# A change to a kernel

A Trainium2 kernel in Tile. Each change is traced through the code before it is run; then its result is given, and at the end why.

## The inputs

From the reference program:

~~~python
kernel_name = 'mk_perceiver_d2_seqx_r2_13f1aa'
~~~

The reference program's inputs, by name, type and shape:

~~~text
x: float32 [16, 64, 512]
ctx_1024: float32 [16, 1601, 512]
mask_Bx1xSxS2_bk1: bool [16, 1, 64, 1601]
L0_xattn_w_sim: float32 [1536]
L0_xattn_b_sim: float32 [1]
L0_xattn_W_qv: float32 [2048, 512]
L0_xattn_b_qv: float32 [512]
L0_attn_Wq: float32 [512, 512]
L0_attn_bq: float32 [512]
L0_attn_Wk: float32 [512, 512]
L0_attn_bk: float32 [512]
L0_attn_Wv: float32 [512, 512]
L0_attn_bv: float32 [512]
L0_attn_Wo: float32 [512, 512]
L0_attn_bo: float32 [512]
L0_ffn_router_w: float32 [512, 8]
L0_ffn_router_b: float32 [8]
L0_ffn_routed_w1: float32 [8, 512, 256]
L0_ffn_routed_w3: float32 [8, 512, 256]
L0_ffn_routed_w2: float32 [8, 256, 512]
L0_ffn_shared_w1: float32 [2, 512, 256]
L0_ffn_shared_w3: float32 [2, 512, 256]
L0_ffn_shared_w2: float32 [2, 256, 512]
L1_xattn_Wq: float32 [512, 512]
L1_xattn_bq: float32 [512]
L1_xattn_Wk: float32 [512, 512]
L1_xattn_bk: float32 [512]
L1_xattn_Wv: float32 [512, 512]
L1_xattn_bv: float32 [512]
L1_xattn_Wo: float32 [512, 512]
L1_xattn_bo: float32 [512]
L1_attn_Wq: float32 [512, 512]
L1_attn_Wk: float32 [512, 512]
L1_attn_Wv: float32 [512, 512]
L1_attn_lq1: float32 [16]
L1_attn_lq2: float32 [16]
L1_attn_lk1: float32 [16]
L1_attn_lk2: float32 [16]
L1_attn_Wo: float32 [512, 512]
L1_attn_bo: float32 [512]
L1_attn_ln1_g: float32 [512]
L1_attn_ln1_b: float32 [512]
L1_attn_ln2_g: float32 [512]
L1_attn_ln2_b: float32 [512]
L1_attn_W1: float32 [2048, 512]
L1_attn_b1: float32 [2048]
L1_attn_W2: float32 [512, 2048]
L1_attn_b2: float32 [512]
L1_ffn_w1: float32 [2048, 512]
L1_ffn_conv_w: float32 [2048, 1, 3]
L1_ffn_conv_b: float32 [2048]
L1_ffn_w2: float32 [512, 2048]
~~~

## The kernel

This version passes the check below. Parts that the changes do not touch are left out, as marked.

~~~python
import math
from contextlib import ExitStack
import concourse.bass as bass
import concourse.tile as tile
from concourse import mybir
from concourse.bass import ds, ts
from concourse.masks import make_identity
from concourse._compat import with_exitstack
F32 = mybir.dt.float32
U8 = mybir.dt.uint8
U32 = mybir.dt.uint32
BF16 = mybir.dt.bfloat16
AF = mybir.ActivationFunctionType
ALU = mybir.AluOpType
AX = mybir.AxisListType
PSUM = bass.MemoryType.PSUM
P = 128
B, S, D, S2 = 16, 64, 512, 1601
NT = B * S // P
NH = 2
TH = NT // NH
NC = D // P
KT = [(k * P, min(P, S2 - k * P)) for k in range((S2 + P - 1) // P)]
KN = [(n * 512, min(512, S2 - n * 512)) for n in range((S2 + 511) // 512)]
NEXP, NSH, FFE = 8, 2, 256
FF = 2048
NF = FF // P
HX, HDX = 16, 32
# ... lines 29 to 35 left out
for _name, _w in (
    ("sim_w1", NC), ("sim_w2", NC), ("sim_w3", NC), ("a0_bq", NC), ("a0_bk", NC),
    ("x1_bq", NC), ("x1_bk", NC), ("x1_bv", NC), ("ln1_g", NC), ("ln1_b", NC),
    ("ln2_g", NC), ("ln2_b", NC), ("b1", NF), ("conv_b", NF), ("conv_w", 3 * NF),
# ... lines 40 to 43 left out
_ROWS = {n: i for i, n in enumerate(("b_qv", "a0_bv", "a0_bo", "x1_bo", "a1_bo", "a1_b2"))}
# ... lines 45 to 47 left out
def load_unit(g, src, pool=None):
    w = (pool or g.wpool).tile([P, NC, 512], F32, tag="w", name="w")
    g.nc.sync.dma_start(out=w, in_=src.rearrange("(c p) n -> p c n", p=P))
    return w
def load_row(g, pool, name):
    r = pool.tile([P, D], F32, tag="row_" + name, name="row_" + name, bufs=1)
    i = _ROWS[name]
    g.nc.sync.dma_start(out=r, in_=g.rows[i : i + 1, :].to_broadcast([P, D]))
    return r
def col(g, name, i):
    at, n = _COLS[name]
    return g.cols[:, at + i : at + i + 1]
def mm(g, tag="mm"):
    return g.ps.tile([P, 512], F32, tag=tag, name="ps_" + tag, bufs=g.psbufs[tag])
def evac(g, out, in_):
    g.turn ^= 1
    if g.turn:
        g.nc.scalar.copy(out, in_)
# ... lines 66 to 75 left out
def ln_stats(g, pool, tiles):
    nc = g.nc
    n = len(tiles)
    mv = pool.tile([P, n, 2], F32, tag=f"ln_mv{n}", name="ln_mv")
    for i, t in enumerate(tiles):
        st = pool.tile([P, 6], F32, tag="ln_st", name="ln_st")
        nc.vector.bn_stats(st, t)
        nc.vector.bn_aggr(mv[:, i, :], st)
    return mv, rstd_of(g, pool, mv[:, :, 1], n)
def ln_apply(g, out, in_, stats, i):
    mv, r = stats
    g.nc.vector.tensor_scalar(
        out, in_, mv[:, i, 0:1], r[:, i : i + 1], ALU.subtract, ALU.mult
    )
def transpose4(g, src):
    pt = mm(g, tag="tp").rearrange("p (c x) -> p c x", c=NC)
# ... lines 92 to 94 left out
def norm_half(g, small, upool, tpool, h, keep=False):
    stats = ln_stats(g, small, [g.x[t] for t in range(h * TH, (h + 1) * TH)])
    uT = tpool.tile([P, NC, 512], F32, tag="uT", name="uT")
# ... lines 98 to 104 left out
def mm_k(g, out, lhs, rhs, n=NC):
    for c in range(n):
        g.nc.tensor.matmul(out, lhsT=lhs(c), rhs=rhs(c), start=(c == 0), stop=(c == n - 1))
# ... lines 108 to 112 left out
    nc.scalar.activation(p, p, AF.Exp, bias=negm, accum_out=rs)
    nc.vector.reciprocal(rs, rs)
    return negm, rs
def load_ctx_T(g, pool, b, n):
    k0, w = KN[n]
# ... lines 118 to 123 left out
def transpose_keys(g, pool, p, ns=None, out_of=None):
    out = []
    for n in range(len(KN)) if ns is None else ns:
        k0, w = KN[n]
        pt = mm(g, tag="tp").rearrange("p (c x) -> p c x", c=4)
        blocks = (w + P - 1) // P
        tag = "pT" if blocks > 1 else "pT_tail"
        pT = pool.tile([P, blocks, P], F32, tag=tag, name="pT", bufs=None if blocks > 1 else 2)
        for j in range(blocks):
            kw = min(P, w - j * P)
            g.nc.tensor.transpose(pt[:kw, j, :], p[:, k0 + j * P : k0 + j * P + kw], g.ident)
            out.append(pT[:kw, j, :])
        kw = min(P, w)
        (out_of or (lambda o, i: evac(g, o, i)))(pT[:kw, :blocks, :], pt[:kw, :blocks, :])
    return out
def residual(g, small, t, ps, row, tag="res", bufs=None):
# ... lines 140 to 142 left out
def l0_xattn(g, d):
    nc, tc = g.nc, g.tc
    with ExitStack() as es:
        pool = lambda n, k, **kw: es.enter_context(tc.tile_pool(name=n, bufs=k, **kw))
        kpool = pool("x0_k", 6)
        upool = pool("x0_u", TH + 2)
        tpool = pool("x0_t", 2)
        small = pool("x0_small", 4)
        ppool = pool("x0_p", 2)
        ptpool = pool("x0_pt", 4)
        fpool = pool("x0_f", 2)
        spool = pool("x0_s", 1)
        one = pool("x0_one", 1)
# ... lines 156 to 191 left out
        def attended(t, p, rs, mcol):
            pT = transpose_keys(g, ptpool, p)
            po = mm(g, tag="acc")
            for n, (k0, w) in enumerate(KN):
                kb = (w + P - 1) // P
                kw = min(P, w)
# ... lines 198 to 235 left out
        def output(t, hq, bsel):
            eT = encT[t // TH][:, :, ts(t % TH, P)]
            qT = fpool.tile([P, NC, P], F32, tag="hqT", name="hqT")
# ... lines 239 to 248 left out
            po = mm(g, tag="acc")
# ... lines 250 to 259 left out
        for t in range(NT + 2):
            if t > 1:
                output(t - 2, *atts.pop(t - 2))
            if t < NT:
                if t % TH == 0:
                    us, uT = norm_half(g, small, upool, tpool, t // TH)
# ... lines 266 to 282 left out
def l0_attn(g, d):
    nc, tc = g.nc, g.tc
    with ExitStack() as es:
        pool = lambda n, k, **kw: es.enter_context(tc.tile_pool(name=n, bufs=k, **kw))
        tpool = pool("a0_t", 2)
        upool = pool("a0_u", 3)
        small = pool("a0_small", 4)
        vpool = pool("a0_v", TH + 2)
        spool = pool("a0_s", 3)
        one = pool("a0_one", 1)
        wq, wk = g.a0_w
        wv = load_unit(g, d["a0_Wv"])
# ... lines 295 to 298 left out
        nc.gpsimd.affine_select(
            out=causal, in_=causal, compare_op=ALU.is_ge, fill=-1e30, base=0,
            pattern=[[-1, P]], channel_multiplier=1,
# ... lines 302 to 307 left out
        for h in range(NH):
            _, uT = norm_half(g, small, upool, tpool, h)
            qT = tpool.tile([P, NC, 512], F32, tag="qT", name="qT")
            kT = tpool.tile([P, NC, 512], F32, tag="kT", name="kT")
# ... lines 312 to 320 left out
            vs = []
# ... lines 322 to 327 left out
            ps_, os_ = [], []
# ... lines 329 to 338 left out
            for i, (p, rs) in enumerate(ps_):
                pt = mm(g, tag="tp")
                nc.tensor.transpose(pt[:, :P], p, g.ident)
                pT = spool.tile([P, P], F32, tag="pT", name="pT")
                nc.scalar.copy(pT, pt[:, :P])
                po = mm(g, tag="acc")
# ... lines 345 to 354 left out
def run(steps, n=None):
    while n is None or n > 0:
        if next(steps, steps) is steps:
            return
        n = n and n - 1
def l0_ffn(g, d):
    nc, tc = g.nc, g.tc
    g.wk, g.wv = g.wkv(0), g.wkv(1)
    for w, n in ((g.wk, "k"), (g.wv, "v")):
        nc.sync.dma_start(out=w, in_=d["x1_W" + n].rearrange("(c p) n -> p c n", p=P))
    with ExitStack() as es:
        pool = lambda n, k, **kw: es.enter_context(tc.tile_pool(name=n, bufs=k, **kw))
        upool = pool("f0_u", NT)
        tpool = pool("f0_t", 2)
        w2pool = pool("f0_w2", 2)
        spool = pool("f0_s", 3)
        one = pool("f0_one", 1)
        small = pool("f0_small", 2)
        rpool = pool("f0_r", 4)
        NB = 2 * NT + NEXP - 1
# ... lines 375 to 377 left out
        before = one.tile([P, NEXP, NEXP], F32, tag="before", name="before")
# ... lines 379 to 383 left out
        nc.gpsimd.affine_select(
            out=earlier, in_=earlier, compare_op=ALU.is_ge, fill=1.0, base=0,
            pattern=[[-1, P]], channel_multiplier=1,
# ... lines 387 to 396 left out
        for h in range(NH):
            u, uT = norm_half(g, small, upool, tpool, h)
# ... lines 399 to 401 left out
            pl = ps[:, : TH * NEXP].rearrange("p (t e) -> p t e", t=TH)
# ... lines 403 to 420 left out
        pr = mm(g, tag="tp")
# ... lines 422 to 433 left out
        first = one.tile([P, NEXP], F32, tag="first", name="first")
# ... lines 435 to 452 left out
        rows = one.tile([P, NB], U32, tag="rows", name="rows")
# ... lines 454 to 492 left out
        for e in range(NEXP, NEXP + NSH):
# ... lines 494 to 498 left out
            w2 = w2pool.tile([P, FFE // P, D], F32, tag="w2", name="w2")
            nc.sync.dma_start(out=w2, in_=d["e_w2"][e].rearrange("(c p) n -> p c n", p=P))
            for h in range(NH):
                hT = spool.tile([P, FFE // P, 512], F32, tag="hT", name="hT")
                for f in range(FFE // P):
                    ps1 = mm(g)
                    mm_k(g, ps1, lambda c: w13[:, 0, c, ts(f, P)], lambda c: uTs[h][:, c, :])
                    ps3 = mm(g)
                    mm_k(g, ps3, lambda c: w13[:, 1, c, ts(f, P)], lambda c: uTs[h][:, c, :])
                    si = spool.tile([P, 512], F32, tag="si", name="si")
                    nc.scalar.activation(si, ps1, AF.Silu)
                    nc.vector.tensor_tensor(hT[:, f, :], si, ps3, ALU.mult)
                for i in range(TH):
                    t = h * TH + i
                    po = mm(g, tag="acc")
                    mm_k(
                        g, po, lambda c: hT[:, c, ts(i, P)], lambda c: w2[:, c, :],
                        n=FFE // P,
                    )
                    nc.vector.tensor_tensor(g.x[t], po, g.x[t], ALU.add)
# ... lines 519 to 524 left out
        for s in range(NB):
            xs = rpool.tile([P, D], F32, tag="xs", name="xs")
            nc.sync.dma_start(out=xs, in_=g.dispatched[ts(s, P), :])
            ws = []
            for k, v in enumerate(views):
                w = rpool.tile([P, 1024], F32, tag=f"we{k}", name="we")
                nc.gpsimd.indirect_dma_start(
                    out=w, out_offset=None, in_=v,
                    in_offset=bass.IndirectOffsetOnAxis(ap=rows[:, s : s + 1], axis=0),
                    bounds_check=(NEXP + NSH) * P - 1,
                )
                ws.append(w)
            pt = mm(g, tag="tp").rearrange("p (c x) -> p c x", c=NC)
            xv = xs.rearrange("t (p c) -> t p c", c=NC)
            for c in range(NC):
                nc.tensor.transpose(pt[:, c, :], xv[:, :, c], g.ident)
            xT = rpool.tile([P, NC, P], F32, tag="xT", name="xT")
            nc.scalar.copy(xT, pt)
            p13 = mm(g).rearrange("p (k f x) -> p k f x", k=2, f=NF2)
            for k in range(2):
                wv = ws[k].rearrange("p (c q f) -> p c q f", c=NC, f=NF2)
                for f in range(NF2):
                    mm_k(g, p13[:, k, f, :], lambda c: wv[:, c, :, f], lambda c: xT[:, c, :])
            si = rpool.tile([P, NF2, P], F32, tag="sib", name="sib")
            nc.scalar.activation(si, p13[:, 0], AF.Silu)
            hT = rpool.tile([P, NF2, P], F32, tag="hTb", name="hTb")
            nc.vector.tensor_tensor(hT, si, p13[:, 1], ALU.mult)
            po = mm(g, tag="acc")
            w2 = ws[2].rearrange("p (c n) -> p c n", c=NF2)
            mm_k(g, po, lambda c: hT[:, c, :], lambda c: w2[:, c, :], n=NF2)
            y = rpool.tile([P, D], F32, tag="yb", name="yb")
            nc.vector.tensor_copy(y, po)
            nc.sync.dma_start(out=g.worked[ts(s, P), :], in_=y)
        for t in range(NT):
            for k in range(2):
                y = rpool.tile([P, D], F32, tag="xs", name="y")
                nc.gpsimd.indirect_dma_start(
                    out=y, out_offset=None, in_=g.worked,
                    in_offset=bass.IndirectOffsetOnAxis(ap=to[:, k, t : t + 1], axis=0),
                    bounds_check=NB * P - 1,
                )
# ... lines 566 to 572 stand in the diff
    NP = HX // 2
    with ExitStack() as es:
# ... lines 575 to 605 stand in the diff
        nc.vector.tensor_tensor(lprod, lq[:, :, 0, :], lq[:, :, 1, :], ALU.mult)
        nc.vector.tensor_reduce(lam, lprod, AX.X, ALU.add)
        nc.scalar.activation(lam, lam, AF.Exp)
        nc.vector.scalar_tensor_tensor(
            lam[:, 0:1], lam[:, 0:1], LAMBDA_INIT, lam[:, 1:2], ALU.add, ALU.subtract
        )
        identb = one.tile([P, P], BF16, tag="identb", name="identb")
        nc.vector.tensor_copy(identb, g.ident)
        zero = one.tile([P, 1], F32, tag="zero", name="zero")
        nc.gpsimd.memset(zero, 0.0)
        def load_cols(src, half):
            w = wpool.tile([P, NC, 256], F32, tag="w", name="w")
            nc.sync.dma_start(
                out=w, in_=src[:, ts(half, 256)].rearrange("(c p) n -> p c n", p=P)
            )
            return w
        def load_rows(src):
            w = wpool.tile([P, 2, 512], F32, tag="w", name="w")
            nc.sync.dma_start(out=w, in_=src.rearrange("(c p) n -> p c n", p=P))
            return w
        def mm_halves(ps, lhs, src):
# ... lines 627 to 667 stand in the diff
            for f in range(NC):
# ... lines 669 to 675 stand in the diff
            )
            qTs[t] = qT
        def prepare(b, qT):
            mk = mpool.tile([P, S2], U8, tag="mk", name="mk")
            for j in range(2):
                nc.sync.dma_start(out=mk[ts(j, S), :], in_=g.mask[b])
            nc.vector.tensor_scalar(mk, mk, 0.0, None, ALU.is_equal)
            qbd = spool.tile([P, NC, 2, S], F32, tag="qbd", name="qbd", bufs=2)
            for j in range(2):
                nc.vector.tensor_scalar(
                    qbd[:, :, j, :], qT[:, :, ts(b % 2, S)], parity[:, j : j + 1], None, ALU.mult
                )
            return mk, qbd
        def scores(b, f, ns, ps_, mk, qbd):
            banks = [(n, j, mm(g)) for n in ns for j in range(2)]
            for n, j, bank in reversed(banks):
                nc.tensor.matmul(
                    bank[:, : KC[n][1]],
                    lhsT=qbd[ts(j, 2 * HDX), f].rearrange("p j s -> p (j s)"),
                    rhs=kTs[b, f, n][ts(j, 2 * HDX), :],
                    start=True, stop=True,
                )
            for n, j, bank in banks:
                k0, w = KC[n]
                nc.vector.copy_predicated(
                    ps_[j][:, k0 : k0 + w], mk[:, k0 : k0 + w], bank[:, :w]
                )
        def attend(b, f, pTs, po):
            for k in reversed(range(len(KT))):
# ... lines 705 to 728 stand in the diff
                otile[t] = spool.tile([P, NC, P], F32, tag="oT", name="oT")
            oT = otile[t]
            nc.vector.tensor_tensor(
                oT[:, :, ts(hb, S)],
                po[:, : NC * S].rearrange("p (f s) -> p f s", f=NC), rb, ALU.mult,
# ... lines 734 to 739 stand in the diff
            )
            py = mm(g, tag="acc")
            mm_halves(py, lambda c: oT[:, c, :], d["x1_Wo"])
            residual(g, apool, t, py, x1bo, "hid", 2)
            otile.pop(t)
        CH = 2
        def products(q, k, out, n):
            kv = k.rearrange("p (j d) -> p j d", d=16).unsqueeze(1).to_broadcast([P, CH, 32, 16])
            for i in range(n // CH):
                pr = prod.tile([P, CH, 32, 16], F32, tag="prod", name="prod")
                qv = q[:, ts(i, CH), :]
                nc.vector.tensor_tensor(pr, qv.unsqueeze(2).to_broadcast([P, CH, 32, 16]), kv, ALU.mult)
                nc.vector.tensor_reduce(
                    out[:, ts(i, CH * 32)], pr.rearrange("p i j d -> p (i j) d"), AX.X, ALU.add
                )
                yield
        def norm_T(src, gname, bname):
            z = apool.tile([P, D], F32, tag="z", name="z")
            ln_apply(g, z, src, ln_stats(g, small, [src]), 0)
            yield
            pt = transpose4(g, z)
            dst = apool.tile([P, NC, P], F32, tag="hT", name="hT", bufs=2)
            for c in range(NC):
                nc.scalar.activation(
                    dst[:, c, :], pt[:, c, :], AF.Identity,
                    scale=col(g, gname, c), bias=col(g, bname, c),
                )
            return dst
# ... lines 768 to 773 stand in the diff
            qkv = []
            for n, s in (("q", float(DA) ** -0.5), ("k", 1.0), ("v", 1.0)):
                ps = mm(g)
                mm_halves(ps, lambda c: hT[:, c, :], d["a1_W" + n])
                o = apool.tile([P, D], F32, tag="qkv" + n, name="qkv")
                nc.scalar.activation(o, ps, AF.Copy, scale=s)
                qkv.append(o)
                yield
            q, k, v = qkv
            att = apool.tile([P, 32, 32], F32, tag="att", name="att")
            raw = att.rearrange("p i j -> p (i j)")
            yield from products(q.rearrange("p (i d) -> p i d", d=16), k, raw, 32)
            nan = apool.tile([P, 32 * 32], U8, tag="nan", name="nan")
            nc.vector.tensor_tensor(nan, raw, raw, ALU.not_equal)
            nc.vector.tensor_scalar(raw, raw, FMAX, -FMAX, ALU.min, ALU.max)
            nc.vector.copy_predicated(raw, nan, zero.to_broadcast([P, 32 * 32]))
            yield
            m = small.tile([P, 32], F32, tag="am", name="am")
            nc.vector.tensor_reduce(m, att, AX.X, ALU.max)
            nc.vector.tensor_tensor(
                att, att, m.unsqueeze(2).to_broadcast([P, 32, 32]), ALU.subtract
            )
            nc.scalar.activation(att, att, AF.Exp)
            yield
            nc.vector.tensor_reduce(m, att, AX.X, ALU.add)
            nc.vector.reciprocal(m, m)
            nc.vector.tensor_scalar(m[:, HA:], m[:, HA:], lam[:, 0:1], None, ALU.mult)
            for c in range(2):
                hs = slice(c * HA, (c + 1) * HA)
                nc.gpsimd.tensor_tensor(
                    att[:, hs, hs], att[:, hs, hs],
                    m[:, hs].unsqueeze(2).to_broadcast([P, HA, HA]), ALU.mult,
                )
            a2 = att[:, :HA, :HA]
            nc.vector.tensor_tensor(a2, a2, att[:, HA:, HA:], ALU.subtract)
            yield
            o = apool.tile([P, D], F32, tag="qkvq", name="o")
            yield from products(a2, v, o, HA)
# ... lines 812 to 816 left out
            nc.vector.reciprocal(inv, big)
            nc.vector.tensor_tensor(o3, o3, inv.unsqueeze(2).to_broadcast([P, HA, 32]), ALU.mult)
            sq = apool.tile([P, D], F32, tag="z", name="sq")
            nc.scalar.activation(sq, o, AF.Square)
            yield
# ... lines 822 to 827 left out
            yield
            nc.vector.reciprocal(r, r)
            nc.vector.scalar_tensor_tensor(
                big, big, 2.0**-64 * math.sqrt(32.0), r, ALU.mult, ALU.is_lt
            )
            nc.vector.scalar_tensor_tensor(r, r, 1.0 - LAMBDA_INIT, big, ALU.mult, ALU.mult)
            nc.vector.tensor_tensor(o3, o3, r.unsqueeze(2).to_broadcast([P, HA, 32]), ALU.mult)
            yield
            oT = apool.tile([P, NC, P], F32, tag="hT", name="oT", bufs=2)
            nc.scalar.copy(oT, transpose4(g, o))
            yield
            py = mm(g)
# ... lines 840 to 845 stand in the diff
            nc.gpsimd.tensor_tensor(g.x[t], g.x[t], u, ALU.add)
            po = mm(g, tag="acc")
            for k in range(4):
                ps = mm(g).rearrange("p (f x) -> p f x", f=4)
                hid = apool.tile([P, 4, P], F32, tag="hid", name="hid", bufs=2)
                for f in range(4):
                    if f % 2 == 0:
                        w = load_cols(d["W1T"][:, ts(k, 512)], f // 2)
                    mm_k(g, ps[:, f, :], lambda c: w[:, c, ts(f % 2, P)], lambda c: h2T[:, c, :])
                    nc.scalar.activation(
                        hid[:, f, :], ps[:, f, :], AF.Relu, bias=col(g, "b1", 4 * k + f)
                    )
                yield
                for f in range(4):
                    if f % 2 == 0:
                        w = load_rows(d["W2T"][ds(k * 512 + f * P, 256), :])
                    nc.tensor.matmul(
                        po, lhsT=hid[:, f, :], rhs=w[:, f % 2, :],
                        start=(k + f == 0), stop=(k + f == 6),
                    )
                yield
            nc.vector.tensor_tensor(g.x[t], po, g.x[t], ALU.add)
            yield
            yield from last(t)
        def ternary_weights():
            for n, name in enumerate(("w1T", "w2T")):
                def load(k):
                    src = d[name][:, ts(k // 2, 512)] if n == 0 else d[name][ts(k // 2, 512), :]
                    return load_cols(src, k % 2)
                part = small.tile([P, 8], F32, tag="wpart", name="wpart", bufs=1)
                for k in range(8):
                    nc.vector.tensor_reduce(
                        part[:, k : k + 1], load(k), AX.XY, ALU.add, apply_absolute_value=True
                    )
                    yield
                ps = mm(g, tag="tp")
                nc.tensor.matmul(ps[:, :8], lhsT=g.ones, rhs=part, start=True, stop=True)
                inv, sc = g.tinv[:, n : n + 1], small.tile([P, 1], F32, tag="wsc", name="wsc")
                nc.vector.tensor_reduce(inv, ps[:, :8], AX.X, ALU.add)
                nc.vector.tensor_scalar(inv, inv, 1.0 / (D * FF), EPS, ALU.mult, ALU.max)
                nc.vector.reciprocal(sc, inv)
                yield
                for k in range(8):
                    w = load(k)
                    wb = apool.tile([P, NC, 256], BF16, tag="hT", name="wb", bufs=2)
                    nc.vector.tensor_scalar(w, w, sc, 1.0, ALU.mult, ALU.min)
                    nc.vector.tensor_scalar(w, w, -1.0, MAGIC, ALU.max, ALU.add)
                    nc.vector.tensor_scalar(wb, w, MAGIC, None, ALU.subtract)
                    dst = g.tern[4 * n + k // 2].rearrange("p (c n) -> p c n", c=NC)
                    nc.sync.dma_start(out=dst[:, :, ts(k % 2, 256)], in_=wb)
                    yield
        def scale_of(amax, tag):
# ... lines 898 to 900 left out
            nc.vector.reciprocal(sc, sc)
            nc.vector.tensor_scalar(sc, sc, 127.0, None, ALU.mult)
            nc.vector.reciprocal(inv, sc)
            return sc, inv
        def across(c):
            dg = spool.tile([P, P], F32, tag="dg", name="dg")
            nc.vector.tensor_scalar(dg, g.ident, c, None, ALU.mult)
            pb = mm(g, tag="tp")
            nc.tensor.matmul(pb[:, :P], lhsT=g.ones, rhs=dg, start=True, stop=True)
            r = spool.tile([P, P], F32, tag="across", name="across")
            nc.scalar.copy(r, pb[:, :P])
            return r.unsqueeze(1).to_broadcast([P, 4, P])
# ... lines 913 to 916 left out
        def last(t):
# ... lines 918 to 927 left out
            pt = g.ps.tile([P, NC, P], BF16, tag="tp", name="ps_tq", bufs=g.psbufs["tp"])
            for c in range(NC):
                nc.tensor.transpose(pt[:, c, :], q[:, ts(c, P)], identb)
            uT = apool.tile([P, NC, P], BF16, tag="hT", name="uT", bufs=2)
# ... lines 932 to 936 left out
            for k in range(4):
                w = load_ternary(k)
                ps = mm(g).rearrange("p (f x) -> p f x", f=4)
                for f in range(4):
                    mm_k(g, ps[:, f, :], lambda c: w[:, c, ts(f, P)], lambda c: uT[:, c, :])
                yield
                hs = apool.tile([P, 4, 2, S], F32, tag="hid", name="hs", bufs=2)
# ... lines 944 to 946 left out
                y = prod.tile([P, 4, 2, S], F32, tag="prod", name="y")
                for f in range(4):
                    i = 4 * k + f
                    nc.scalar.activation(
                        y[:, f], hs[:, f], AF.Identity,
                        scale=col(g, "conv_w", 3 * i + 1), bias=col(g, "conv_b", i),
                    )
                yield
                for f in range(4):
                    i = 4 * k + f
                    nc.vector.scalar_tensor_tensor(
                        y[:, f, :, 1:], hs[:, f, :, :-1], col(g, "conv_w", 3 * i), y[:, f, :, 1:],
                        ALU.mult, ALU.add,
                    )
                    nc.vector.scalar_tensor_tensor(
                        y[:, f, :, :-1], hs[:, f, :, 1:], col(g, "conv_w", 3 * i + 2),
                        y[:, f, :, :-1], ALU.mult, ALU.add,
                    )
                yield
                s = apool.tile([P, 4, P], F32, tag=("qkvq", "qkvk", "qkvv", "u2")[k], name="sT")
                nc.scalar.activation(s, y.rearrange("p f b s -> p f (b s)"), AF.Silu)
                sT.append(s)
# ... lines 969 to 972 left out
            yield
            top = small.tile([P, P], F32, tag="top", name="top", bufs=1)
            nc.vector.tensor_reduce(top, big.rearrange("p f t -> p t f"), AX.X, ALU.max)
            yield
            pt = mm(g, tag="tp")
            nc.tensor.transpose(pt[:, :P], top, g.ident)
            amax = small.tile([P, 1], F32, tag="amax", name="amax")
            nc.vector.tensor_reduce(amax, pt[:, :P], AX.X, ALU.max)
            sc, inv = scale_of(amax, "sc2")
            nc.vector.tensor_scalar(inv, inv, g.tinv[:, 1:2], None, ALU.mult)
            yield
            scb = across(sc)
            qT = apool.tile([P, NF, P], BF16, tag="att", name="qT")
            for k in range(4):
                nc.vector.tensor_tensor(sT[k], sT[k], scb, ALU.mult)
                nc.vector.tensor_scalar(
                    qT[:, ts(k, 4), :], sT[k], MAGIC, MAGIC, ALU.add, ALU.subtract
                )
                if k % 2 == 1:
                    yield
            po = mm(g, tag="acc")
            for k in range(4):
                w = load_ternary(4 + k)
                for f in range(4):
                    nc.tensor.matmul(
                        po, lhsT=qT[:, 4 * k + f, :], rhs=w[:, f, :],
                        start=(k + f == 0), stop=(k + f == 6),
                    )
            o = apool.tile([P, D], F32, tag="hid", name="o", bufs=2)
# ... lines 1002 to 1016 stand in the diff
                    nc.gpsimd.memset(p, -1e15)
                    ps_.append(p)
                scores(b, f, (0, 1), ps_, mk, qbd)
                if pending is not None:
                    first = transpose_keys(g, ptpool, pending[2][0], (0, 1), nc.scalar.copy)
                scores(b, f, (2, 3), ps_, mk, qbd)
                if f == 0:
                    sums = small.tile([P, NP], F32, tag="rs8", name="rs8")
                for j, p in enumerate(ps_):
                    negm = small.tile([P, 1], F32, tag="negm", name="negm")
                    nc.vector.tensor_reduce(negm, p, AX.X, ALU.max, negate=True)
                    nc.scalar.activation(
                        p, p, AF.Exp, bias=negm, accum_out=sums[:, 2 * f + j : 2 * f + j + 1]
                    )
                if pending is not None:
                    pTs = [
                        first + transpose_keys(g, ptpool, pending[2][0], (2, 3), nc.scalar.copy),
                        transpose_keys(g, ptpool, pending[2][1], None, nc.scalar.copy),
                    ]
# ... lines 1036 to 1057 stand in the diff
                    load_ctx(b + 1)
            if b % 2 == 1:
                run(behind)
        pTs = [transpose_keys(g, ptpool, p) for p in pending[2]]
# ... lines 1062 to 1078 stand in the diff
    g.ps = ctx.enter_context(tc.tile_pool(name="psum", bufs=2, space=PSUM))
# ... lines 1080 to 1086 stand in the diff
    make_identity(nc, g.ident)
    g.ones = const.tile([P, P], F32, tag="ones", name="ones")
    nc.gpsimd.memset(g.ones, 1.0)
    g.cols = const.tile([P, NCOLS], F32, tag="cols", name="cols")
    nc.sync.dma_start(out=g.cols, in_=d["cols"])
    g.misc = const.tile([P, NMISC], F32, tag="misc", name="misc")
    nc.sync.dma_start(out=g.misc, in_=d["misc"].to_broadcast([P, NMISC]))
# ... lines 1094 to 1104 stand in the diff
    def columns(v):
        return np.asarray(v).reshape(-1, P).T
    a = {}
    a["x"] = np.asarray(i["x"]).reshape(B * S, D)
    a["ctx"] = np.asarray(i["ctx_1024"])
    a["ctx_T"] = a["ctx"].transpose(0, 2, 1)
    a["mask"] = np.asarray(i["mask_Bx1xSxS2_bk1"]).reshape(B, S, S2)
    w_sim = np.asarray(i["L0_xattn_w_sim"])
    conv_w = np.asarray(i["L1_ffn_conv_w"]).reshape(NF, P, 3).transpose(1, 0, 2)
    parts = {
        "sim_w1": columns(w_sim[:D]), "sim_w2": columns(w_sim[D : 2 * D]),
        "sim_w3": columns(w_sim[2 * D :]),
        "a0_bq": columns(i["L0_attn_bq"]), "a0_bk": columns(i["L0_attn_bk"]),
        "x1_bq": columns(i["L1_xattn_bq"]), "x1_bk": columns(i["L1_xattn_bk"]),
# ... lines 1119 to 1121 left out
        "b1": columns(i["L1_attn_b1"]), "conv_b": columns(i["L1_ffn_conv_b"]),
        "conv_w": conv_w.reshape(P, 3 * NF),
    }
    a["cols"] = np.concatenate([parts[n] for n in _COLS], axis=1)
    rows = {
        "b_qv": "L0_xattn_b_qv", "a0_bv": "L0_attn_bv", "a0_bo": "L0_attn_bo",
        "x1_bo": "L1_xattn_bo", "a1_bo": "L1_attn_bo", "a1_b2": "L1_attn_b2",
    }
    a["rows"] = np.stack([np.asarray(i[rows[n]]) for n in _ROWS])
# ... lines 1131 to 1145 left out
    for n in "qk":
        w = np.asarray(i["L1_attn_W" + n]).reshape(HA, DA, 2, D).transpose(2, 0, 1, 3)
        a["a1_W" + n] = w.reshape(D, D).T
    w = np.asarray(i["L1_attn_Wv"]).reshape(HA, 2 * DA, D).transpose(1, 0, 2)
    a["a1_Wv"] = w.reshape(D, D).T
# ... lines 1151 to 1156 left out
def kernel(**inputs):
    import concourse.bacc as _bacc
    from concourse.bass_utils import run_bass_kernel_spmd as _run
    nc = _bacc.Bacc("TRN2", target_bir_lowering=False, num_devices=1)
    arrays, d = {}, {}
    for name, a in layout(inputs).items():
        arrays[f"in_{name}_dram"] = a
        d[name] = nc.dram_tensor(
            f"in_{name}_dram", a.shape, mybir.dt.from_np(a.dtype), kind="ExternalInput"
        ).ap()
    out = nc.dram_tensor("out_0_dram", (B * S, D), F32, kind="ExternalOutput").ap()
# ... lines 1168 to 1171 left out
~~~

## The check

Each version is built for the chip and then run in the instruction-level simulator with its race detector on. The run must end, and the outputs must be finite and agree with the reference within bounds. A version can fail by a data race, a semaphore race, a deadlock, NaN or inf, wrong values, a read of memory that it has not written, or a refusal by the build. The simulator fills memory that was never written with NaN and refuses most reads of bytes that still belong to an earlier tile. Tile gives a tile its slot at its first write; tiles of one tag take their slots in the order in which the code first writes them, while other ready work may be reordered; a deadlock over slots is found when the kernel is built.

## Change 1, to the kernel above

~~~diff
--- before.py
+++ after.py
@@ -566,7 +566,11 @@
                 nc.vector.scalar_tensor_tensor(
                     g.x[t], y, gate[:, k, t : t + 1], g.x[t], ALU.mult, ALU.add
                 )
-KC = [(0, 384), (384, 384), (768, 384), (1152, 449)]
+            nc.sync.dma_start(out=g.between[ts(t, P), :], in_=g.x[t])
+KB = 384
+K4 = 4 * KB
+KR = S2 - K4
+KC = [(n * KB, KB + (KR if n == 3 else 0)) for n in range(4)]
 def l1_layer(g, d, out):
     nc, tc = g.nc, g.tc
     wk, wv = g.wk, g.wv
@@ -575,31 +579,33 @@
         pool = lambda n, k, **kw: es.enter_context(tc.tile_pool(name=n, bufs=k, **kw))
         one = pool("l1_one", 1)
         small = pool("l1_small", 2)
-        cpool = pool("x1_c", 3)
+        spool = pool("x1_s", 1)
+        cpool = pool("x1_c", 2)
+        wsum = pool("x1_w", 1)
         kpool = pool("x1_k", 6)
-        vpool = pool("x1_v", 15)
+        tpool = pool("x1_t", 1)
+        vpool = pool("x1_v", 4)
         mpool = pool("x1_m", 1)
         ppool = pool("x1_p", 4)
-        ptpool = pool("x1_pt", 6)
-        spool = pool("x1_s", 1)
+        ptpool = pool("x1_pt", 5)
         apool = pool("a1_s", 1)
         prod = pool("a1_prod", 1)
-        wpool = pool("l1_w", 6)
-        x1bo = load_row(g, one, "x1_bo")
-        a1bo, b2 = load_row(g, one, "a1_bo"), load_row(g, one, "a1_b2")
+        wpool = pool("l1_w", 4)
+        def row_of(name):
+            r = apool.tile([P, D], F32, tag="row", name="row")
+            i = _ROWS[name]
+            nc.sync.dma_start(out=r, in_=g.rows[i : i + 1, :].to_broadcast([P, D]))
+            return r
         parity = one.tile([P, 2], F32, tag="parity", name="parity")
         nc.gpsimd.memset(parity, 0.0)
         for r in range(4):
             nc.gpsimd.memset(parity[ts(r, HDX), r % 2 : r % 2 + 1], float(HDX) ** -0.5)
-        spread = one.tile([NP, 2, NC, P], F32, tag="spread", name="spread")
-        nc.gpsimd.memset(spread, 0.0)
+        side = one.tile([P, 2], F32, tag="side", name="side")
+        nc.gpsimd.memset(side, 0.0)
         for j in range(2):
-            for pl in range(2):
-                nc.gpsimd.memset(spread[:, j, :, ds((2 * pl + j) * HDX, HDX)], 1.0)
-            nc.gpsimd.affine_select(
-                out=spread[:, j], in_=spread[:, j], compare_op=ALU.is_equal, fill=0.0,
-                base=0, pattern=[[-2, NC], [-1, 2], [0, 2 * HDX]], channel_multiplier=1,
-            )
+            nc.gpsimd.memset(side[ts(j, S), j : j + 1], 1.0)
+        fold = one.tile([P, S], F32, tag="fold", name="fold")
+        nc.vector.tensor_tensor(fold, g.ident[:, :S], g.ident[:, S:], ALU.add)
         lam = one.tile([P, 2], F32, tag="lam", name="lam")
         lq = g.misc[:, 9 : 9 + 4 * DA].rearrange("p (k q d) -> p k q d", k=2, q=2)
         lprod = one.tile([P, 2, DA], F32, tag="lprod", name="lprod")
@@ -627,41 +633,162 @@
             for half in range(2):
                 w = load_cols(src, half)
                 mm_k(g, ps[:, ts(half, 256)], lhs, lambda c: w[:, c, :])
-        ctxs, kTs, vs = {}, {}, {}
+        kTs, vs = {}, {}
+        def weight_sums(w, name):
+            w = w.rearrange("p (i c) (g h n) -> p i c g h n", i=2, g=2, h=2)
+            a11, a21 = w[:, 0, :, :, 0, :], w[:, 0, :, :, 1, :]
+            a12, a22 = w[:, 1, :, :, 0, :], w[:, 1, :, :, 1, :]
+            new = lambda n: wsum.tile([P, 2, 2, P], F32, tag=f"{name}{n}", name="wsum")
+            s2, s3, s4 = (new(n) for n in range(3))
+            for c in range(2):
+                nc.vector.tensor_tensor(s3[:, c], a11[:, c], a21[:, c], ALU.subtract)
+                nc.vector.tensor_tensor(a21[:, c], a21[:, c], a22[:, c], ALU.add)
+                nc.vector.tensor_tensor(s2[:, c], a21[:, c], a11[:, c], ALU.subtract)
+                nc.vector.tensor_tensor(s4[:, c], a12[:, c], s2[:, c], ALU.subtract)
+            return {"11": a11, "12": a12, "22": a22, "s1": a21, "s2": s2, "s3": s3, "s4": s4}
+        aks = weight_sums(wk, "k")
+        avs = weight_sums(wv, "v")
+        xs, rest = {}, {}
         def load_ctx(b):
-            for n, (k0, w) in enumerate(KC):
-                tag = "ctxT" if n < 3 else "ctxT_last"
-                t = cpool.tile([P, NC, w], F32, tag=tag, name=tag, bufs=None if n < 3 else 1)
-                nc.sync.dma_start(
-                    out=t, in_=g.ctx_T[b, :, k0 : k0 + w].rearrange("(c p) k -> p c k", p=P)
-                )
-                ctxs[b, n] = t
-        def project_k(b, f, n):
-            w = KC[n][1]
-            ps = mm(g)
-            mm_k(g, ps[:, :w], lambda c: wk[:, c, ts(f, P)], lambda c: ctxs[b, n][:, c, :])
-            tag = "kT" if n < 3 else "kT_last"
-            kT = kpool.tile([P, w], F32, tag=tag, name=tag, bufs=None if n < 3 else 2)
-            nc.scalar.activation(kT, ps[:, :w], AF.Identity, bias=col(g, "x1_bk", f))
-            kTs[b, f, n] = kT
-        def project_v(b, half, n):
-            k0, w = KC[n]
-            for k in range((w + P - 1) // P):
-                kw = min(P, w - k * P)
+            src = g.ctx_T[b].rearrange("(i c p) k -> p i c k", i=2, p=P)
+            for m in range(2):
+                x = {}
+                for i in range(2):
+                    for n in range(2):
+                        t = cpool.tile([P, 2, KB], F32, tag=f"x{i}{n}", name="ctx")
+                        nc.sync.dma_start(out=t, in_=src[:, i, :, ts(2 * m + n, KB)])
+                        x[f"{i + 1}{n + 1}"] = t
+                xs[b, m] = x
+            r = cpool.tile([P, 3, 2, KR], F32, tag="rest", name="rest", bufs=1)
+            for i in range(2):
+                nc.sync.dma_start(out=r[:, i], in_=src[:, i, :, K4:])
+            rest[b] = r
+        def sum_ctx(b):
+            for m in range(2):
+                x = xs[b, m]
+                t1, t2, t4 = (
+                    cpool.tile([P, 2, KB], F32, tag=f"t{n}", name="ctxsum") for n in (1, 2, 4)
+                )
+                nc.gpsimd.tensor_tensor(t1, x["12"], x["11"], ALU.subtract)
+                nc.gpsimd.tensor_tensor(t2, x["22"], t1, ALU.subtract)
+                nc.gpsimd.tensor_tensor(t4, x["21"], t2, ALU.subtract)
+                nc.gpsimd.tensor_tensor(x["12"], x["22"], x["12"], ALU.subtract)
+                x.update(t1=t1, t2=t2, t3=x.pop("12"), t4=t4)
+            r = rest[b]
+            nc.gpsimd.tensor_tensor(r[:, 2], r[:, 1], r[:, 0], ALU.subtract)
+        def seven(mul, parts):
+            c11, c12, c21, c22 = parts
+            b1, b2, b3 = (mm(g)[:, :KB] for _ in range(3))
+            new = lambda n: tpool.tile([P, KB], F32, tag=n, name=n, bufs=2 if n == "p1" else 1)
+            def put(c, bank):
+                o, bias = c
+                i = bank if len(o.shape) == 2 else bank.rearrange("p (j n) -> p j n", n=P)
+                if bias is None:
+                    nc.scalar.copy(o, i)
+                else:
+                    nc.scalar.activation(o, i, AF.Identity, bias=bias)
+            def add(c, t):
+                o = c[0]
+                i = t if len(o.shape) == 2 else t.rearrange("p (j n) -> p j n", n=P)
+                nc.gpsimd.tensor_tensor(o, o, i, ALU.add)
+            mul(b1, "11", "11", True)
+            p1, p6, p7 = new("p1"), new("p6"), new("p7")
+            put((p1, None), b1)
+            yield
+            mul(b2, "s2", "t2", True)
+            put((p6, None), b2)
+            add((p6,), p1)
+            yield
+            mul(b3, "s1", "t1", True)
+            put(c22, b3)
+            yield
+            mul(b1, "12", "21", False)
+            put(c11, b1)
+            yield
+            mul(b2, "s3", "t3", False)
+            put((p7, None), b2)
+            add((p7,), p1)
+            add(c22, p7)
+            yield
+            mul(b3, "s4", "22", False)
+            put(c12, b3)
+            add(c12, p6)
+            yield
+            mul(b2, "22", "t4", False)
+            put(c21, b2)
+            add(c21, p1)
+            yield
+        def project_k(b, h, m):
+            x = xs[b, m]
+            parts = []
+            for f in (2 * h, 2 * h + 1):
+                for n in (2 * m, 2 * m + 1):
+                    w = KC[n][1]
+                    kT = kpool.tile(
+                        [P, w], F32, tag="kT" if w == KB else "kT_last", name="kT",
+                        bufs=None if w == KB else 2,
+                    )
+                    kTs[b, f, n] = kT
+                    parts.append((kT[:, :KB], col(g, "x1_bk", f)))
+            def mul(bank, i, j, first):
+                for c in range(2):
+                    nc.tensor.matmul(
+                        bank, lhsT=aks[i][:, c, h, :], rhs=x[j][:, c, :],
+                        start=first and c == 0, stop=c == 1,
+                    )
+            yield from seven(mul, parts)
+            if m == 1:
                 ps = mm(g)
-                mm_k(
-                    g, ps[:kw, :256],
-                    lambda c: ctxs[b, n][:, c, ds(k * P, kw)],
-                    lambda c: wv[:, c, ts(half, 256)],
-                )
-                v = vpool.tile([P, 256], F32, tag="v", name="v")
-                nc.scalar.copy(v[:kw], ps[:kw, :256])
-                vs[b, half, k0 // P + k] = v[:kw]
+                r = rest[b]
+                for j, (p, q, a, i) in enumerate((("11", "12", 0, 1), ("s1", "22", 0, 2))):
+                    for c in range(4):
+                        nc.tensor.matmul(
+                            ps[:, ts(j, KR)], lhsT=aks[(p, q)[c // 2]][:, c % 2, h, :],
+                            rhs=r[:, (a, i)[c // 2], c % 2, :], start=c == 0, stop=c == 3,
+                        )
+                for j in range(2):
+                    f = 2 * h + j
+                    nc.scalar.activation(
+                        kTs[b, f, 3][:, KB:], ps[:, ts(j, KR)], AF.Identity,
+                        bias=col(g, "x1_bk", f),
+                    )
+        def project_v(b, h, m):
+            x = xs[b, m]
+            tiles = []
+            for n in range(2):
+                v = vpool.tile([P, KB // P, 2, P], F32, tag="v", name="v")
+                tiles.append(v)
+                for j in range(KB // P):
+                    vs[b, h, (2 * m + n) * (KB // P) + j] = v[:, j]
+            parts = [(tiles[n][:, :, i, :], None) for i in range(2) for n in range(2)]
+            def mul(bank, i, j, first):
+                for k in range(KB // P):
+                    for c in range(2):
+                        nc.tensor.matmul(
+                            bank[:, ts(k, P)], lhsT=x[j][:, c, ts(k, P)], rhs=avs[i][:, c, h, :],
+                            start=first and c == 0, stop=c == 1,
+                        )
+            yield from seven(mul, parts)
+            if m == 1:
+                ps = mm(g)
+                r = rest[b]
+                for j, (p, q, a, i) in enumerate((("11", "12", 0, 1), ("s1", "22", 0, 2))):
+                    for c in range(4):
+                        nc.tensor.matmul(
+                            ps[:KR, ts(j, P)], lhsT=r[:, (a, i)[c // 2], c % 2, :],
+                            rhs=avs[(p, q)[c // 2]][:, c % 2, h, :], start=c == 0, stop=c == 3,
+                        )
+                v = vpool.tile([P, 2, P], F32, tag="v_last", name="v", bufs=1)
+                nc.scalar.copy(
+                    v[:KR], ps[:KR, : 2 * P].rearrange("p (i n) -> p i n", i=2)
+                )
+                vs[b, h, len(KT) - 1] = v[:KR]
         def queries(t):
             u = apool.tile([P, D], F32, tag="u2", name="u")
-            ln_apply(g, u, g.x[t], ln_stats(g, small, [g.x[t]]), 0)
-            yield
-            uT = apool.tile([P, NC, P], F32, tag="u2T", name="uT")
+            nc.sync.dma_start(out=u, in_=g.between[ts(t, P), :])
+            ln_apply(g, u, u, ln_stats(g, small, [u]), 0)
+            yield
+            uT = apool.tile([P, NC, P], F32, tag="hT", name="uT", bufs=2)
             nc.scalar.copy(uT, transpose4(g, u))
             yield
             ps = mm(g).rearrange("p (f x) -> p f x", f=NC)
@@ -669,7 +796,7 @@
                 if f % 2 == 0:
                     wq = load_cols(d["x1_Wq"], f // 2)
                 mm_k(g, ps[:, f, :], lambda c: wq[:, c, ts(f % 2, P)], lambda c: uT[:, c, :])
-            qT = spool.tile([P, NC, P], F32, tag="qT", name="qT", bufs=2)
+            qT = spool.tile([P, NC, P], F32, tag="qT", name="qT")
             at, n = _COLS["x1_bq"]
             nc.vector.tensor_tensor(
                 qT, ps, g.cols[:, at : at + n].unsqueeze(2).to_broadcast([P, NC, P]), ALU.add
@@ -705,24 +832,27 @@
                 for r in reversed(range(4)):
                     nc.tensor.matmul(
                         po[ts(r, HDX), ts(f, S)],
-                        lhsT=vs[b, f // 2, k][:, ts(4 * (f % 2) + r, HDX)],
+                        lhsT=vs[b, f // 2, k][:, f % 2, ts(r, HDX)],
                         rhs=pTs[r // 2][k][:, ts(r % 2, S)],
                         start=(k == len(KT) - 1), stop=(k == 0),
                     )
         otile, qTs = {}, {}
         def finish(b, po, rs8):
             t, hb = divmod(b, 2)
-            pt = mm(g, tag="tp")
-            nc.tensor.transpose(pt[:NP, :P], rs8, g.ident)
-            rsT = small.tile([NP, P], F32, tag="rsT", name="rsT")
-            nc.vector.reciprocal(rsT, pt[:NP, :P])
+            r8 = small.tile([P, NP], F32, tag="r8", name="r8")
+            nc.vector.reciprocal(r8, rs8)
+            wide = spool.tile([P, NP, 2, HDX], F32, tag="wide", name="wide")
+            nc.vector.tensor_tensor(
+                wide, r8.unsqueeze(2).unsqueeze(3).to_broadcast([P, NP, 2, HDX]),
+                side.unsqueeze(1).unsqueeze(3).to_broadcast([P, NP, 2, HDX]), ALU.mult,
+            )
             pr = mm(g, tag="tp")
             for f in range(NC):
-                for j in range(2):
-                    nc.tensor.matmul(
-                        pr[:, ts(f, S)], lhsT=spread[:, j, f, :], rhs=rsT[:, ts(j, S)],
-                        start=(j == 0), stop=(j == 1),
-                    )
+                nc.tensor.matmul(
+                    pr[:, ts(f, S)],
+                    lhsT=wide[:, ts(f, 2)].rearrange("p h j d -> p (h j d)"), rhs=fold,
+                    start=True, stop=True,
+                )
             rb = spool.tile([P, NC, S], F32, tag="rb", name="rb")
             nc.scalar.copy(rb.rearrange("p f s -> p (f s)"), pr[:, : NC * S])
             if hb == 0:
@@ -734,6 +864,10 @@
             )
             if hb == 0:
                 return
+            xt = apool.tile([P, D], F32, tag="x", name="x")
+            nc.sync.dma_start(out=xt, in_=g.between[ts(t, P), :])
+            g.x[t] = xt
+            x1bo = row_of("x1_bo")
             at, n = _COLS["x1_bv"]
             nc.vector.tensor_tensor(
                 oT, oT, g.cols[:, at : at + n].unsqueeze(2).to_broadcast([P, NC, P]), ALU.add
@@ -768,6 +902,7 @@
         def later(t):
             u = apool.tile([P, D], F32, tag="u", name="u")
             ln_apply(g, u, g.x[t], ln_stats(g, small, [g.x[t]]), 0)
+            a1bo = row_of("a1_bo")
             yield
             hT = yield from norm_T(u, "ln1_g", "ln1_b")
             yield
@@ -840,6 +975,7 @@
             mm_halves(py, lambda c: oT[:, c, :], d["a1_Wo"])
             nc.vector.tensor_tensor(o, py, a1bo, ALU.add)
             nc.gpsimd.tensor_tensor(u, u, o, ALU.add)
+            b2 = row_of("a1_b2")
             yield
             h2T = yield from norm_T(u, "ln2_g", "ln2_b")
             nc.gpsimd.tensor_tensor(u, u, b2, ALU.add)
@@ -1002,15 +1138,16 @@
             nc.vector.scalar_tensor_tensor(o, po, inv, g.x[t], ALU.mult, ALU.add)
             nc.sync.dma_start(out=out[ts(t, P), :], in_=o)
         load_ctx(0)
-        for n in range(len(KC)):
-            project_k(0, 0, n)
+        sum_ctx(0)
+        for project in (project_k, project_v):
+            for m in range(2):
+                run(project(0, 0, m))
         run(queries(0))
         pending = None
-        behind, asked = ternary_weights(), iter(())
+        behind, asked, current = ternary_weights(), iter(()), iter(())
         for b in range(B):
             mk, qbd = prepare(b, qTs[b // 2])
             for f in range(NC):
-                bk, fk = divmod(b * NC + f + 1, NC)
                 ps_ = []
                 for j in range(2):
                     p = ppool.tile([P, S2], F32, tag="p", name="p")
@@ -1036,22 +1173,29 @@
                 before = pending
                 if b % 2 == 1 and f == 0 and b + 1 < B:
                     asked = queries(b // 2 + 1)
-                for n in range(len(KC)):
-                    if bk < B:
-                        project_k(bk, fk, n)
-                    if n == 0:
-                        if before is not None:
-                            attend(*before[:2], pTs, before[3])
-                            if f == 0:
-                                finish(b - 1, *before[3:])
-                        if f == 0:
-                            po = mm(g, tag="acc")
-                            if b % 2 == 0 and b > 0:
-                                behind = later(b // 2 - 1)
-                        pending = (b, f, ps_, po, sums)
-                    if f % 2 == 0:
-                        project_v(b, f // 2, n)
-                    run(behind, 1 if f % 2 == 1 or b % 2 + f == 0 and n < 2 else 3 + f // 2)
+                if before is not None:
+                    attend(*before[:2], pTs, before[3])
+                    if f == 0:
+                        finish(b - 1, *before[3:])
+                if f == 0:
+                    po = mm(g, tag="acc")
+                    if b % 2 == 0 and b > 0:
+                        behind = later(b // 2 - 1)
+                pending = (b, f, ps_, po, sums)
+                if f % 2 == 0:
+                    work = [project_v(b, f // 2, m) for m in range(2)] if b + f > 0 else []
+                else:
+                    bk, h = (b, 1) if f == 1 else (b + 1, 0)
+                    if f == 3 and bk < B:
+                        sum_ctx(bk)
+                    work = [project_k(bk, h, m) for m in range(2)] if bk < B else []
+                for n in range(4):
+                    if n % 2 == 0 and work:
+                        current = work.pop(0)
+                    run(current, 4)
+                    run(behind, 1 if b % 2 + f == 0 and n < 2 else 2 + n % 2)
+                    if n % 2 == 1:
+                        run(current)
                     if n == 3:
                         run(asked, 1)
                 if f == 2 and b + 1 < B:
@@ -1062,17 +1206,17 @@
         attend(*pending[:2], pTs, pending[3])
         finish(B - 1, *pending[3:])
         run(later(NT - 1))
-def start(ctx, tc, d):
+def start(ctx, tc, d, const, xpool):
     nc = tc.nc
     g = Ctx()
     g.nc, g.tc, g.turn = nc, tc, 0
     g.ctx, g.ctx_T, g.mask, g.rows = d["ctx"], d["ctx_T"], d["mask"], d["rows"]
-    const = ctx.enter_context(tc.tile_pool(name="const", bufs=1))
     dram = ctx.enter_context(tc.tile_pool(name="dram", bufs=1, space=bass.MemoryType.DRAM))
     NB = 2 * NT + NEXP - 1
     g.dispatched = dram.tile([NB * P, D], F32, tag="dispatched", name="dispatched")
     g.worked = dram.tile([NB * P, D], F32, tag="worked", name="worked")
     g.tern = dram.tile([8, P, NC * 512], BF16, tag="tern", name="tern")
+    g.between = dram.tile([B * S, D], F32, tag="between", name="between")
     g.tinv = const.tile([P, 2], F32, tag="tinv", name="tinv")
     g.wkv = lambda n: const.tile([P, NC, 512], F32, tag=f"wkv{n}", name="wkv")
     g.a0_w = []
@@ -1080,7 +1224,7 @@
     g.psbufs = {"mm": 4, "tp": 2, "acc": 2}
     g.x = []
     for t in range(NT):
-        xt = const.tile([P, D], F32, tag=f"x{t}", name="xt")
+        xt = xpool.tile([P, D], F32, tag=f"x{t}", name="xt")
         nc.sync.dma_start(out=xt, in_=d["x"][ts(t, P), :])
         g.x.append(xt)
     g.ident = const.tile([P, P], F32, tag="ident", name="ident")
@@ -1094,11 +1238,13 @@
     return g
 @with_exitstack
 def perceiver_kernel(ctx: ExitStack, tc: tile.TileContext, d: dict, out: bass.AP):
-    g = start(ctx, tc, d)
-    with tc.tile_pool(name="weights", bufs=3) as g.wpool:
-        l0_xattn(g, d)
-        l0_attn(g, d)
-        l0_ffn(g, d)
+    const = ctx.enter_context(tc.tile_pool(name="const", bufs=1))
+    with tc.tile_pool(name="x", bufs=1) as xpool:
+        g = start(ctx, tc, d, const, xpool)
+        with tc.tile_pool(name="weights", bufs=3) as g.wpool:
+            l0_xattn(g, d)
+            l0_attn(g, d)
+            l0_ffn(g, d)
     l1_layer(g, d, out)
 def layout(i):
     import numpy as np
~~~

### Trace

1. Hunks in order.
 - The l0_ffn tail writes each g.x[t] to DRAM `g.between`; KC stays three chunks of 384 plus one of 449, now written with K4=1536 and KR=65.
 - Pools change: cpool 2, vpool 4, ptpool 5, wpool 4, new wsum and tpool. `row_of` replaces resident bias rows; `side` and `fold` replace `spread`.
 - `weight_sums`, `sum_ctx` and `seven` are new, and `load_ctx` is rewritten. project_k and project_v become generators that hold three "mm" banks.
 - queries reads `g.between`; qT drops to one buffer. attend indexes v by `f % 2`.
 - finish uses `wide`/`fold` and reloads x. later uses `row_of`. The main loop interleaves `current`. `start` moves x to its own pool.

2. Algebra of the sums. `a11 = w[:, 0, :, :, 0, :]` takes contraction half 0 and column block 2g; a21 is block 2g+1; a12 and a22 are contraction half 1. In place, a21 becomes S1=A21+A22, after s3=A11-A21 has read it. Then S2=S1-A11 and S4=A12-S2. sum_ctx gives T1=B12-B11, T2=B22-T1, t4=B21-T2 and T3=B22-B12, the last in the "12" tile after t1 has read it. This is Winograd's set with T4 negated.

3. Does `add((p7,), p1)` miss P6? Bank b2 first holds P6, and `mul(b2, "s3", "t3", False)` is meant to add P7 to it, so p7 = P6+P7+P1. Then c22 = P5+p7, c12 = (P5+P3)+(P6+P1), c21 = (P6+P7+P4')+P1 and c11 = P1+P2. All four are right, provided the second and third uses of a bank accumulate. The scheme therefore rests on written bits being set when `first=False` runs.

4. Bits in project_k. Each mul writes `bank`, 384 columns in one matmul. With first=True, c=0 starts: the bank's bits are cleared and then set over all 384 columns. c=1 adds. On the chip a later mul with start=False finds every bit set and adds. The scalar copy between them changes no bits, and on the chip a partial sum may be read under a synchronised dependency. On the chip the keys come out right.

5. Bits in project_v. The code is `for k in range(KB // P)`, three trips, with `bank[:, ts(k, P)]` and `start=first and c == 0`.
 - k=0: c=0 starts and sets columns 0-127; c=1 adds.
 - k=1: c=0 starts again. The Trainium skill's PSUM page says a start clears the bits of the whole 2 KiB bank on the quadrants written, not only the output's columns. Bits 0-127 are now clear, with their data intact; bits 128-255 are set.
 - k=2: a third start clears 128-255 and leaves only 256-383 set.
 The first copy out of b1 is right, so p1 is right.

6. The next use of that bank is `mul(b1, "12", "21", False)`. On the chip, at k=0, c=0, start is False and bits 0-127 are clear, so the matmul overwrites P1 with the c=0 part of P2; c=1 adds its part. Columns 0-127 hold P2 alone. Columns 128-255 do the same at k=1. Only 256-383 hold P1+P2. So c11 lacks P1 for two key blocks of three. Bank b2 likewise loses P6 before P7, spoiling p7, c22 and c21 (the third mul finds the bits set and adds onto that faulty sum). Bank b3 loses P5 before P3, spoiling c12. Does anything restore the bits or add the lost products? `put` only copies, and `add` brings p1, p6 or p7, which the formulas already count. Nothing does. The numbers stay finite.

7. Reach: the first trip is project_v(0,0,0), a middle one (7,1,1), the last (15,1,1); all use this mul. `vs` feeds `attend`, then oT, the Wo product and the residual into x, hence the output. Key blocks 0, 1, 3, 4, 6, 7, 9 and 10 of twelve have wrong V.

8. Remainder: keys 1536-1600 use (11,r0)+(12,r1) and (s1,r0)+(22,r1-r0), which equals A21·B1+A22·B2. Each column group completes before the next start, so the shared bank does no harm there.

9. Slots of "mm" (4). After `run(current, 4)`, b2 and b3 are still live while b1 has had its last read. behind then takes at most two steps, using the fourth slot and b1's. The next `run(current, 4)` covers yields five to seven and the tail. scores takes its four banks only once `current` has ended. No cycle appears.

10. V and K slots. project_v makes four "v" tiles per (b,h); project_v(b,1) comes after attend(b,1) in the code, and attend(b,0) comes earlier still, so four slots suffice. project_k(b,h) makes six kT and two kT_last, requested after scores of the previous pair. load_ctx(b+1) follows project_v(b,1) at f=2, and sum_ctx(b+1) comes at f=3 before its readers.

11. finish: `wide[p,h,j,d] = r8[p,h]*side[p,j]`, and `fold` sums rows s and s+64. Output row (h,j,d) receives 1/sum of head pair h, parity j, which matches attend's `r // 2` and `r % 2`. lhsT is 128 wide and the output is 64 columns.

12. DRAM and small tiles. All of `between` is written before l1_layer loads it, with Tile tracking the tile. The single "x" slot is rewritten in finish only after `run(behind)` has ended the former later(t). qT's one slot is rewritten after prepare of the odd b has read it. GpSimd operands (t1, p6, c22) are all SBUF. The SBUF total cannot be formed from the printed lines.

13. Weighing: the certain fault is project_v's repeated start in one bank, which makes later accumulations overwrite in two thirds of the columns. On the chip it is an arithmetic loss on every schedule, with no NaN and no race. The forecast is finite wrong values.

Verdict before the run: it gives wrong values (chance of passing: 5 in 100).

### Result

The version deadlocked.

~~~text
DeadlockException: Deadlock detected!
Tile mk_5498 (needed by I-5499, InstDMACopy from kernel.py::808) is waiting for a slot of tag 'mk' (without tag= or offset=, a tile's tag is its name) of pool 'x1_m' (bufs=1); all of that tag's slots are held by mk_4538.
Tile ctx_5202 (needed by I-5203, InstDMACopy from kernel.py::659) is waiting for a slot of tag 'x11' of pool 'x1_c' (bufs=2); all of that tag's slots are held by ctx_4250, ctx_4258.
Tile rest_5212 (needed by I-5213, InstDMACopy from kernel.py::664) is waiting for a slot of tag 'rest' (without tag= or offset=, a tile's tag is its name) of pool 'x1_c' (bufs=1); all of that tag's slots are held by rest_4260.
Tile row_6802 (needed by I-6803, InstDMACopy from kernel.py::597) is waiting for a slot of tag 'row' (without tag= or offset=, a tile's tag is its name) of pool 'a1_s' (bufs=1); all of that tag's slots are held by row_6734.
Tile u_8294 (needed by I-8295, InstDMACopy from kernel.py::788) is waiting for a slot of tag 'u2' of pool 'a1_s' (bufs=1); all of that tag's slots are held by u_5791.
Tile x_9477 (needed by I-9478, InstDMACopy from kernel.py::868) is waiting for a slot of tag 'x' (without tag= or offset=, a tile's tag is its name) of pool 'a1_s' (bufs=1); all of that tag's slots are held by x_6732.
Tile p_5215 (needed by I-5216, InstMemset from kernel.py::1154) is waiting for a slot of tag 'p' (without tag= or offset=, a tile's tag is its name) of pool 'x1_p' (bufs=4); all of that tag's slots are held by p_4603, p_4605, p_4887, p_4889.
Tile pT_4677 (needed by I-4682, InstTensorCopy from kernel.py::137) is waiting for a slot of tag 'pT' (without tag= or offset=, a tile's tag is its name) of pool 'x1_pt' (bufs=5); all of that tag's slots are held by pT_4620, pT_4627, pT_4652, pT_4663, pT_4670.
Tile ps_tp_4910 (needed by I-4912, InstMatmult from kernel.py::134) is waiting for a slot of tag 'tp' of pool 'psum' (bufs=2); all of that tag's slots are held by ps_tp_4676, ps_tp_4903.
[cut]
~~~

## Why change 1 failed

Another version passed the same check. Against the failing version (the hunks that bear on the fault; 6 others are left out):

~~~diff
--- before.py
+++ after.py
@@ -587,7 +588,7 @@
         vpool = pool("x1_v", 4)
         mpool = pool("x1_m", 1)
         ppool = pool("x1_p", 4)
-        ptpool = pool("x1_pt", 5)
+        ptpool = pool("x1_pt", 6)
         apool = pool("a1_s", 1)
         prod = pool("a1_prod", 1)
         wpool = pool("l1_w", 4)
@@ -677,47 +678,36 @@
             r = rest[b]
             nc.gpsimd.tensor_tensor(r[:, 2], r[:, 1], r[:, 0], ALU.subtract)
         def seven(mul, parts):
-            c11, c12, c21, c22 = parts
-            b1, b2, b3 = (mm(g)[:, :KB] for _ in range(3))
-            new = lambda n: tpool.tile([P, KB], F32, tag=n, name=n, bufs=2 if n == "p1" else 1)
-            def put(c, bank):
-                o, bias = c
-                i = bank if len(o.shape) == 2 else bank.rearrange("p (j n) -> p j n", n=P)
+            c11, c12, c21, c22, above, below = parts
+            shaped = lambda x: x.rearrange("p (j n) -> p j n", n=P) if len(c11.shape) == 3 else x
+            new = lambda n: shaped(tpool.tile([P, KB], F32, tag=n, name=n))
+            def times(i, j):
+                bank = mm(g)[:, :KB]
+                mul(bank, i, j)
+                return shaped(bank)
+            def put(o, i, bias):
                 if bias is None:
                     nc.scalar.copy(o, i)
                 else:
                     nc.scalar.activation(o, i, AF.Identity, bias=bias)
-            def add(c, t):
-                o = c[0]
-                i = t if len(o.shape) == 2 else t.rearrange("p (j n) -> p j n", n=P)
-                nc.gpsimd.tensor_tensor(o, o, i, ALU.add)
-            mul(b1, "11", "11", True)
-            p1, p6, p7 = new("p1"), new("p6"), new("p7")
-            put((p1, None), b1)
-            yield
-            mul(b2, "s2", "t2", True)
-            put((p6, None), b2)
-            add((p6,), p1)
-            yield
-            mul(b3, "s1", "t1", True)
-            put(c22, b3)
-            yield
-            mul(b1, "12", "21", False)
-            put(c11, b1)
-            yield
-            mul(b2, "s3", "t3", False)
-            put((p7, None), b2)
-            add((p7,), p1)
-            add(c22, p7)
-            yield
-            mul(b3, "s4", "22", False)
-            put(c12, b3)
-            add(c12, p6)
-            yield
-            mul(b2, "22", "t4", False)
-            put(c21, b2)
-            add(c21, p1)
-            yield
+            add = lambda o, a, b: nc.gpsimd.tensor_tensor(o, a, b, ALU.add)
+            p1, u2, u3, p5 = new("p1"), new("u2"), new("u3"), new("p5")
+            put(p1, times("11", "11"), None)
+            nc.vector.tensor_tensor(u2, times("s2", "t2"), p1, ALU.add)
+            put(c11, times("12", "21"), above)
+            add(c11, c11, p1)
+            p7 = times("s3", "t3")
+            if below is None:
+                nc.vector.tensor_tensor(u3, p7, u2, ALU.add)
+            else:
+                nc.vector.scalar_tensor_tensor(u3, p7, below, u2, ALU.add, ALU.add)
+            put(p5, times("s1", "t1"), None)
+            add(c22, u3, p5)
+            add(p5, p5, u2)
+            put(c12, times("s4", "22"), above)
+            add(c12, c12, p5)
+            put(c21, times("22", "t4"), None)
+            add(c21, c21, u3)
         def project_k(b, h, m):
             x = xs[b, m]
             parts = []
@@ -760,15 +751,15 @@
                 tiles.append(v)
                 for j in range(KB // P):
                     vs[b, h, (2 * m + n) * (KB // P) + j] = v[:, j]
-            parts = [(tiles[n][:, :, i, :], None) for i in range(2) for n in range(2)]
-            def mul(bank, i, j, first):
+            parts = [tiles[n][:, :, i, :] for i in range(2) for n in range(2)] + [None, None]
+            def mul(bank, i, j):
                 for k in range(KB // P):
                     for c in range(2):
                         nc.tensor.matmul(
                             bank[:, ts(k, P)], lhsT=x[j][:, c, ts(k, P)], rhs=avs[i][:, c, h, :],
-                            start=first and c == 0, stop=c == 1,
+                            start=c == 0, stop=c == 1,
                         )
-            yield from seven(mul, parts)
+            seven(mul, parts)
             if m == 1:
                 ps = mm(g)
                 r = rest[b]
~~~

The cause is `ptpool = pool("x1_pt", 5)`, which was 6 before the change.

`transpose_keys` makes one tile per entry of `KN`. The first three entries are 512 wide and use tag "pT"; the 65-wide tail uses "pT_tail". A pair of `p` tiles therefore writes 3 + 3 = 6 "pT" tiles.

`attend` runs `for k in reversed(range(len(KT)))` and, inside it, reads `pTs[r // 2][k]` for both head pairs. After the tail, its next block is k=11, which needs the third tile of each head pair. That includes the sixth "pT" tile. Meanwhile all five earlier tiles still have readers at later steps of the same loop, likely held in order because every matmul writes `po`.

The message shows this: pT_4677, needed by I-4682, waits while pT_4620, pT_4627, pT_4652, pT_4663 and pT_4670 hold the slots. The ids fit two tiles from `first`, the third of head pair 0, then two of head pair 1, at likely the first `attend`. ps_tp_4676 cannot be evacuated, and the waits for p_5215, mk_5498 and the rest likely follow from it.

`ptpool = pool("x1_pt", 6)` cures this by covering the working set. The earlier passing kernel had the same `attend` order, protected by its six buffers. The rule comes from the message and the code's tile count.

On a chip. The build stops while the instructions are being ordered, so no program exists and nothing reaches a chip.

The trace in hindsight. No step counted tag "pT". Step 1 lists "ptpool 5" and step 10 checks only "v" and kT slots. Step 9's "No cycle appears" covered "mm" alone. It was assumed that five transposed tiles were enough. `tag = "pT" if blocks > 1 else "pT_tail"` with the four entries of `KN` gives three per head pair, and `pTs[r // 2][k]` keeps both pairs' tiles live at once: six against five.

Steps 5 and 6 describe a second fault that this build never reached (not run). In `project_v`, the start at each `ts(k, P)` clears the bank's written bits. The skill's PSUM page supports the conclusion that the later `start=first and c == 0` with first False overwrites two of three column groups. The passing version does not have it: `times` takes its own `mm(g)` bank for each product, and `start=c == 0` opens every group, none of which is resumed.

Step 13 took that loss as the outcome and forecast finite wrong values, but a slot deadlock stops the build before any value exists.

To carry over. When a change lowers a pool's `bufs`, count for each tag the tiles that must be live together before the first reader can release one. Here that is three "pT" tiles per head pair times two head pairs, because `attend` reads both head pairs from the last key block down.
